# A change to a kernel

A Trainium2 kernel in Tile for eight cores. Each change is traced through the code before it is run; then its result is given, and at the end why.

## The inputs

From the reference program:

~~~python
kernel_name = 'mk_flamingo_gated_d1_seqx_r4_226f30'
~~~

The reference program's inputs, by name, type and shape, before any split over the cores:

~~~text
x: bfloat16 [4, 512, 256]
ctx_1024: bfloat16 [4, 512, 256]
fside_BxSx3_0: bfloat16 [4, 512, 3]
g_xattn: bfloat16 [1]
g_ffn: bfloat16 [1]
L0_xattn_Wq: bfloat16 [256, 256]
L0_xattn_bq: bfloat16 [256]
L0_xattn_Wk: bfloat16 [256, 256]
L0_xattn_bk: bfloat16 [256]
L0_xattn_Wv: bfloat16 [256, 256]
L0_xattn_bv: bfloat16 [256]
L0_xattn_Wo: bfloat16 [256, 256]
L0_xattn_bo: bfloat16 [256]
L0_xattn_dist_emb: bfloat16 [33, 16]
L0_ffn_gate_w: bfloat16 [16, 256]
L0_ffn_w1: bfloat16 [16, 256, 128]
L0_ffn_w3: bfloat16 [16, 256, 128]
L0_ffn_w2: bfloat16 [16, 128, 256]
~~~

## The kernel

This version passes the check below.

~~~python
import concourse.bass as bass
import concourse.tile as tile
from concourse import mybir
from concourse.masks import make_identity
BF = mybir.dt.bfloat16
F32 = mybir.dt.float32
ACT = mybir.ActivationFunctionType
OP = mybir.AluOpType
AXL = mybir.AxisListType
I32 = mybir.dt.int32
U16 = mybir.dt.uint16
ET = mybir.EngineType
AX = ("core_a", "core_b")
TBASE = 2178
BINS = [(5.0 * b / 32) ** 2 for b in range(33)]
def input_shard_spec():
    return {
        "x": (AX, "hbm", None),
        "ctx_1024": (AX, None, None),
        "fside_BxSx3_0": (AX, None, None),
    }
def kernel(tc, ins, outs):
    nc = tc.nc
    x_d, ctx_d, pos_d = ins["x"][0], ins["ctx_1024"][0], ins["fside_BxSx3_0"][0]
    emb_d = ins["L0_xattn_dist_emb"]
    out_d = outs[0]
    PE, V, S, G = nc.tensor, nc.vector, nc.scalar, nc.gpsimd
    with tc.sbuf_pool(name="c", bufs=1) as cp, \
         tc.sbuf_pool(name="w", bufs=2) as wk, \
         tc.psum_pool(name="big", bufs=2) as pb, \
         tc.psum_pool(name="sml", bufs=2) as ps, \
         tc.psum_pool(name="acc", bufs=2) as pa, \
         tc.manual_schedule():
        def T(shape, dt=BF, name=None):
            return cp.tile(shape, dt, name=name)
        def PS(dt=F32, name="p"):
            return ps.tile([128, 512], dt, tag="s", name=name)
        def PA(dt=F32, name="p"):
            return pa.tile([128, 512], dt, tag="a", name=name)
        xt = T([128, 2, 256], name="xt")
        cx = T([128, 4, 256], name="cx")
        wts = {n: T([128, 2, 256], name=n) for n in ("Wq", "Wk", "Wv", "Wo")}
        bcol = {n: T([128, 2], name=n) for n in ("bk", "bq", "bv")}
        bo = T([1, 256], name="bo")
        em = T([128, 33, 16], name="em")
        bkr = T([1, 256], name="bkr")
        posk = T([128, 4, 3], name="posk")
        gts = T([128, 2], name="gts")
        gw = T([16, 256], name="gw")
        w1 = T([128, 16, 2, 128], name="w1")
        w3 = T([128, 16, 2, 128], name="w3")
        w2 = T([128, 16, 256], name="w2")
        def ldw(eng, n):
            eng.dma_start(out=wts[n][:], in_=ins["L0_xattn_" + n].rearrange("(o p) n -> p o n", p=128))
        nc.scalar.dma_start(out=xt[:], in_=x_d.rearrange("(t p) d -> p t d", p=128))
        ldw(nc.scalar, "Wk")
        pid = nc.sync.partition_id()
        half = pid % 2
        cv = ctx_d.rearrange("(t p) d -> p t d", p=128)
        nc.sync.dma_start(out=cx[:, 0:2], in_=cv[:, bass.ds(half * 2, 2)])
        ldw(nc.sync, "Wq")
        nc.sync.dma_start(out=cx[:, 2:4], in_=cv[:, bass.ds(2 - half * 2, 2)])
        pv = pos_d.rearrange("(t p) c -> p t c", p=128)
        nc.sync.dma_start(out=posk[:, 0:2], in_=pv[:, bass.ds(half * 2, 2)])
        nc.sync.dma_start(out=posk[:, 2:4], in_=pv[:, bass.ds(2 - half * 2, 2)])
        ldw(nc.sync, "Wv")
        ldw(nc.sync, "Wo")
        nc.sync.dma_start(out=gts[:, 0:1], in_=ins["g_xattn"][:].partition_broadcast(128))
        nc.sync.dma_start(out=gts[:, 1:2], in_=ins["g_ffn"][:].partition_broadcast(128))
        nc.sync.dma_start(out=bkr[:], in_=ins["L0_xattn_bk"].rearrange("(o p) -> o p", o=1))
        nc.sync.dma_start(out=bo[:], in_=ins["L0_xattn_bo"].rearrange("(o p) -> o p", o=1))
        nc.sync.dma_start(out=gw[:], in_=ins["L0_ffn_gate_w"][:, :])
        for c in range(2):
            e = slice(c * 8, c * 8 + 8)
            nc.sync.dma_start(out=w1[:, e], in_=ins["L0_ffn_w1"][e].rearrange("e (p o) i -> p e o i", o=2))
            nc.sync.dma_start(out=w3[:, e], in_=ins["L0_ffn_w3"][e].rearrange("e (p o) i -> p e o i", o=2))
            nc.sync.dma_start(out=w2[:, e], in_=ins["L0_ffn_w2"][e].rearrange("e i h -> i e h"))
        wz = T([128, 256], name="wz")
        V.memset(wz[:], 0.0)
        ones = T([1, 128], name="ones")
        V.memset(ones[:], 1.0)
        mhalf = T([128, 2], F32, name="mhalf")
        V.memset(mhalf[:], -0.5)
        idf = T([128, 128], F32, name="idf")
        make_identity(nc, idf[:])
        idb = T([128, 128], name="idb")
        V.tensor_copy(idb[:], idf[:])
        VA = T([128, 4, 16, 17], name="VA")
        G.memset(VA[:, :, :, 16:17], 1.0)
        hmask = T([128, 4], F32, name="hmask")
        V.tensor_reduce(hmask[:], idf[:].rearrange("p (c h d) -> p h c d", c=2, d=16), AXL.XY, OP.add)
        M4 = T([128, 4, 128], name="M4")
        for n in ("bk", "bq", "bv"):
            nc.gpsimd.dma_start(out=bcol[n][:], in_=ins["L0_xattn_" + n].rearrange("(o p) -> p o", p=128))
        nc.gpsimd.dma_start(out=em[:], in_=emb_d[:, :].partition_broadcast(128))
        G.tensor_copy(M4[:], hmask[:].unsqueeze(2).to_broadcast([128, 4, 128]))
        atw = T([1, 1], F32, name="atw")
        S.activation(atw[:], ones[0:1, 0:1], ACT.Exp)
        warm = pb.tile([128, 2, 512], F32, tag="b", name="warm")
        def heat(n, dst=None):
            for _ in range(n):
                PE.matmul(warm[:, 0, 0:256] if dst is None else dst, wz[:, 0:128], wz[:], start=True, stop=True)
        heat(16)
        st = T([128, 2, 6], F32, name="st")
        mv1 = T([128, 2, 2], F32, name="mv1")
        rs1 = T([128, 2], F32, name="rs1")
        def ln1(t):
            V.bn_stats(st[:, t, :], xt[:, t, :])
            V.bn_aggr(mv1[:, t, :], st[:, t, :])
            V.tensor_scalar(rs1[:, t:t + 1], mv1[:, t, 1:2], 1e-5, None, OP.add)
            G.tensor_tensor(rs1[:, t:t + 1], rs1[:, t:t + 1], mhalf[:, 0:1], OP.pow)
        ln1(0)
        ln1(1)
        pk9 = T([128, 4, 9], name="pk9")
        pq9 = T([128, 2, 9], name="pq9")
        G.memset(pk9[:, :, 6:9], 1.0)
        G.memset(pq9[:, :, 3:6], 1.0)
        thr = T([128, 34], F32, name="thr")
        G.iota(thr[:], [[1, 34]], base=0, channel_multiplier=0, allow_small_or_imprecise_dtypes=True)
        G.tensor_tensor(thr[:], thr[:], thr[:], OP.mult)
        G.tensor_scalar(thr[:], thr[:], 25.0 / 1024, None, OP.mult)
        G.memset(thr[:, 33:34], 3e38)
        sx = T([128, 2, 2, 16], F32, name="sx")
        G.memset(sx[:], -60.0)
        VAg = T([128, 2, 16, 17], name="VAg")
        G.memset(VAg[:], 1.0)
        gl = T([128, 6], F32, name="gl")
        G.memset(gl[:], 0.0)
        oneb = T([128, 1], name="oneb")
        G.memset(oneb[:], 1.0)
        onec = T([128, 1], F32, name="onec")
        G.memset(onec[:], 1.0)
        psq = T([128, 4, 3], F32, name="psq")
        n2 = T([128, 4], F32, name="n2")
        def pos_rows():
            G.tensor_tensor(psq[:], posk[:, :, 0:3], posk[:, :, 0:3], OP.mult)
            G.tensor_tensor(n2[:], psq[:, :, 0], psq[:, :, 1], OP.add)
            G.tensor_tensor(n2[:], n2[:], psq[:, :, 2], OP.add)
            G.tensor_scalar(n2[:], n2[:], 1.0 - 2.0 ** -18, None, OP.mult)
            G.tensor_copy(pk9[:, :, 0:3], posk[:, :, 0:3])
            G.tensor_scalar(pq9[:, :, 0:3], posk[:, 0:2, 0:3], -2.0, None, OP.mult)
            for i in range(3):
                G.tensor_copy(pk9[:, :, 3 + i], n2[:])
                if i < 2:
                    G.tensor_tensor(n2[:], n2[:], pk9[:, :, 3 + i], OP.subtract)
            G.tensor_copy(pq9[:, :, 6:9], pk9[:, 0:2, 3:6])
        pos_rows()
        xh = T([128, 2, 256], name="xh")
        cT = T([128, 2, 512], name="cT")
        KT = T([128, 2, 512], name="KT")
        xT = T([128, 2, 256], name="xT")
        qs = T([128, 2, 256], name="qs")
        Qe = T([128, 2, 4, 256], name="Qe")
        bqf = T([128, 2], F32, name="bqf")
        tpc, kps, tpxs, qps, vps = {}, {}, {}, {}, {}
        def ctx_T_pe(hb):
            tp = tpc[hb] = PS(BF, "tpc") if hb == 0 else PA(BF, "tpc")
            for o in range(2):
                for k in range(2):
                    PE.transpose(tp[:, o * 256 + k * 128:o * 256 + (k + 1) * 128],
                                 cx[:, hb * 2 + k, o * 128:(o + 1) * 128], idb[:])
        def ctx_T_ev(hb):
            (V.tensor_copy if hb == 0 else S.copy)(cT[:, :, hb * 256:(hb + 1) * 256], tpc[hb][:].rearrange("p (o k) -> p o k", o=2))
        def k_pe(hb):
            kp = kps[hb] = PA(F32, "kp") if hb == 0 else PS(F32, "kp")
            for f in range(2):
                for o in range(2):
                    PE.matmul(kp[:, f * 256:(f + 1) * 256], wts["Wk"][:, o, f * 128:(f + 1) * 128],
                              cT[:, o, hb * 256:(hb + 1) * 256],
                              start=(f == 0 and o == 0), stop=(o == 1), skip_group_check=True)
        def k_ev(hb):
            ks = slice(hb * 256, (hb + 1) * 256)
            for f in range(2):
                src = kps[hb][:, f * 256:(f + 1) * 256]
                if hb == 0:
                    S.activation(KT[:, f, ks], src, ACT.Identity, bias=bcol["bk"][:, f:f + 1])
                else:
                    V.tensor_scalar(KT[:, f, ks], src, bkf[:, f:f + 1], None, OP.add)
        def xh_dve(t):
            V.tensor_scalar(xh[:, t, :], xt[:, t, :], mv1[:, t, 0:1], rs1[:, t:t + 1], OP.subtract, OP.mult)
        def x_T_pe(t):
            tp = tpxs[t] = PS(BF, "tpx")
            for o in range(2):
                PE.transpose(tp[:, o * 128:(o + 1) * 128], xh[:, t, o * 128:(o + 1) * 128], idb[:])
        def x_T_ev(t):
            V.tensor_copy(xT[:, :, t * 128:(t + 1) * 128], tpxs[t][:, 0:256].rearrange("p (o q) -> p o q", o=2))
        def q_pe(t):
            qp = qps[t] = PS(F32, "qp")
            for f in range(2):
                for o in range(2):
                    PE.matmul(qp[:, f * 128:(f + 1) * 128], wts["Wq"][:, o, f * 128:(f + 1) * 128],
                              xT[:, o, t * 128:(t + 1) * 128],
                              start=(f == 0 and o == 0), stop=(o == 1), skip_group_check=True)
        def q_ev(t, f):
            q = slice(t * 128, (t + 1) * 128)
            V.tensor_scalar(qs[:, f, q], qps[t][:, f * 128:(f + 1) * 128], bqf[:, f:f + 1], 0.25, OP.add, OP.mult)
            (G if t else V).tensor_tensor(Qe[:, f, :, q], qs[:, f, q].unsqueeze(1).to_broadcast([128, 4, 128]), M4[:], OP.mult)
        def v_pe(kb):
            vp = vps[kb] = PS(F32, "vp")
            for o in range(2):
                PE.matmul(vp[:, 0:256], cT[:, o, kb * 128:(kb + 1) * 128], wts["Wv"][:, o, :], start=(o == 0), stop=(o == 1))
        def v_ev(kb):
            V.tensor_copy(VA[:, kb, :, 0:16], vps[kb][:, 0:256].rearrange("p (h d) -> p h d", d=16))
        xh_dve(0)
        ctx_T_pe(0)
        ctx_T_ev(0)
        x_T_pe(0)
        x_T_ev(0)
        bkf = T([128, 2], F32, name="bkf")
        V.tensor_copy(bqf[:], bcol["bq"][:])
        f0 = T([128, 16], F32, name="f0")
        f0b = T([128, 16], name="f0b")
        Fd = T([128, 16, 128], name="Fd")
        k_pe(0)
        k_ev(0)
        q_pe(0)
        q_ev(0, 0)
        xh_dve(1)
        heat(1)
        ctx_T_pe(1)
        G.tensor_sub(f0[:], em[:, 0, :], em[:, 32, :])
        S.activation(f0b[:], f0[:], ACT.Exp)
        G.affine_select(Fd[:], f0b[:].unsqueeze(2).to_broadcast([128, 16, 128]), [[0, 16], [1, 128]],
                        OP.is_equal, 1.0, base=0, channel_multiplier=-1)
        pT = T([9, 6, 128], name="pT")
        cand = [T([128, 2, 2, 128], name="cand%d" % i) for i in range(2)]
        cnt = T([128, 2, 2], F32, name="cnt")
        ncand = T([1, 2], F32, name="ncand")
        ncandi = T([1, 3], I32, name="ncandi")
        nps = {}
        def near_T():
            tp = ps.tile([128, 1024], BF, tag="s", name="tpn")
            for i in range(6):
                src = pk9[:, i, :] if i < 4 else pq9[:, i - 4, :]
                PE.transpose(tp[0:9, i * 128:(i + 1) * 128], src, idb[:])
            V.tensor_copy(pT[:].rearrange("p a q -> p (a q)"), tp[0:9, 0:768])
        def near_d2(i):
            np_ = nps[i] = PS(F32, "nd")
            for k in range(2):
                PE.matmul(np_[:, k * 256:(k + 1) * 256], pT[:, i * 2 + k, :], pT[:, 4:6, :].rearrange("p a q -> p (a q)"),
                          start=(k == 0), stop=True, skip_group_check=True)
        def near_c(i):
            for qb in range(2):
                V.tensor_scalar(cand[i][:, :, qb, :], nps[i][:].rearrange("p (k a q) -> p k a q", k=2, a=2)[:, :, qb, :],
                                25.0, None, OP.is_lt, OP.add, accum_out=cnt[:, i, qb:qb + 1])
        def near_n():
            tp = PS(F32, "nn")
            PE.matmul(tp[0:1, 0:4], onec[:], cnt[:].rearrange("p i a -> p (i a)"), start=True, stop=True)
            V.tensor_copy(ncand[:], tp[0:1, 0:2])
            V.scalar_tensor_tensor(ncand[:], ncand[:], -128.0, tp[0:1, 2:4], OP.add, OP.add)
            V.tensor_scalar(ncandi[:, 0:2], ncand[:], 0.0, None, OP.max)
            V.scalar_tensor_tensor(ncandi[:, 2:3], ncand[:, 0:1], 0.0, ncand[:, 1:2], OP.max, OP.add)
        ex2 = T([128, 2, 2, 16], F32, name="ex2")
        def near_fix(qb):
            q = slice(qb * 128, (qb + 1) * 128)
            V.tensor_tensor(cand[0][:, qb, qb, :], cand[0][:, qb, qb, :], idb[:], OP.subtract)
            gp = PS(F32, "gp")
            for kb in range(4):
                c = cand[kb // 2][:, kb % 2, qb, :]
                for o in range(2):
                    PE.matmul(gp[:, o * 128:(o + 1) * 128], cx[:, kb, o * 128:(o + 1) * 128], c,
                              start=(kb == 0 and o == 0), stop=False, skip_group_check=True)
                PE.matmul(gp[:, 256:259], c, posk[:, kb, :], start=False, stop=(kb == 3), skip_group_check=True)
                PE.matmul(gp[:, 259:260], c, oneb[:], start=False, stop=(kb == 3), skip_group_check=True)
            pg = wk.tile([128, 4], F32, name="pg", bufs=1)
            V.tensor_copy(pg[:], gp[:, 256:260])
            cg = wk.tile([128, 2, 128], BF, name="cg", bufs=1)
            V.tensor_copy(cg[:].rearrange("p o q -> p (o q)"), gp[:, 0:256])
            kv = PS(F32, "kv")
            PE.matmul(kv[:, 0:256], ones[:], bkr[:], start=True, stop=False, skip_group_check=True)
            for o in range(2):
                PE.matmul(kv[:, 0:256], cg[:, o, :], wts["Wk"][:, o, :], start=False, stop=(o == 1), skip_group_check=True)
            for o in range(2):
                PE.matmul(kv[:, 256:512], cg[:, o, :], wts["Wv"][:, o, :], start=False, stop=(o == 1), skip_group_check=True)
            qr = PS(BF, "qr")
            for f in range(2):
                PE.transpose(qr[:, f * 128:(f + 1) * 128], qs[:, f, q], idb[:])
            kr = wk.tile([128, 256], BF, name="kr", bufs=1)
            V.tensor_copy(kr[:], kv[:, 0:256])
            V.tensor_copy(VAg[:, qb, :, 0:16], kv[:, 256:512].rearrange("p (h d) -> p h d", d=16))
            pr = wk.tile([128, 16, 16], F32, name="pr", bufs=1)
            V.tensor_tensor(pr[:].rearrange("p h d -> p (h d)"), kr[:], qr[:, 0:256], OP.mult)
            V.tensor_reduce(sx[:, qb, 1, :], pr[:], AXL.X, OP.add)
            G.tensor_scalar(gl[:, 4 + qb:5 + qb], pg[:, 3:4], 1.5, -1000.0, OP.is_gt, OP.mult)
            far = wk.tile([128, 1], F32, name="far", bufs=1)
            G.tensor_scalar(far[:], pg[:, 3:4], 0.5, 1e30, OP.is_lt, OP.mult)
            df = wk.tile([128, 3], F32, name="df", bufs=1)
            G.tensor_tensor(df[:], pg[:, 0:3], posk[:, qb, 0:3], OP.subtract)
            dd = wk.tile([128, 1], F32, name="dd", bufs=1)
            dq = wk.tile([128, 3], F32, name="dq", bufs=1)
            G.tensor_tensor(dq[:], df[:], df[:], OP.mult)
            G.tensor_tensor(dd[:], dq[:, 0:1], dq[:, 1:2], OP.add)
            G.tensor_tensor(dd[:], dd[:], dq[:, 2:3], OP.add)
            G.tensor_tensor(dd[:], dd[:], far[:], OP.add)
            ge = wk.tile([128, 34], F32, name="ge", bufs=1)
            G.tensor_scalar(ge[:], thr[:], dd[:], None, OP.is_le)
            oh = wk.tile([128, 33], F32, name="oh", bufs=1)
            G.tensor_tensor(oh[:], ge[:, 0:33], ge[:, 1:34], OP.subtract)
            eo = wk.tile([128, 33, 16], F32, name="eo", bufs=1)
            G.tensor_tensor(eo[:], em[:], oh[:].unsqueeze(2).to_broadcast([128, 33, 16]), OP.mult)
            n = 33
            while n > 1:
                m = n // 2
                G.tensor_tensor(eo[:, 0:m], eo[:, 0:m], eo[:, n - m:n], OP.add)
                n -= m
            G.tensor_copy(sx[:, qb, 0, :], eo[:, 0, :])
            G.tensor_tensor(sx[:, qb, 0, :], sx[:, qb, 0, :], em[:, 32, :], OP.subtract)
            G.tensor_tensor(sx[:, qb, 0, :], sx[:, qb, 0, :], sx[:, qb, 1, :], OP.add)
        ld = lambda i: nc.values_load(ncandi[0:1, i:i + 1], engines=[ET.PE, ET.DVE, ET.Pool], min_val=0, max_val=1 << 18)
        regs = {}
        def near_ld():
            regs[2] = ld(2)
        def near_if():
            with tc.If(regs[2] > 0):
                for qb in range(2):
                    with tc.If(ld(qb) > 0):
                        near_fix(qb)
        cor = T([128, 2, 16, 17], F32, name="cor")
        lim = T([128, 2, 16], F32, name="lim")
        def near_ex(qb):
            S.activation(ex2[:, qb].rearrange("p a h -> p (a h)"), sx[:, qb].rearrange("p a h -> p (a h)"), ACT.Exp)
        def near_cor(qb):
            df = wk.tile([128, 16], F32, name="cdf")
            V.tensor_tensor(df[:], ex2[:, qb, 0, :], ex2[:, qb, 1, :], OP.subtract)
            V.tensor_tensor(cor[:, qb], VAg[:, qb], df[:].unsqueeze(2).to_broadcast([128, 16, 17]), OP.mult)
            V.tensor_scalar(lim[:, qb], ex2[:, qb, 1, :], 0.25, 1e-25, OP.mult, OP.max)
        ctx_T_ev(1)
        q_ev(0, 1)
        V.tensor_copy(bkf[:], bcol["bk"][:])
        k_pe(1)
        P = {(qb, kb): T([128, 16, 128], name="P%d%d" % (qb, kb)) for qb in range(2) for kb in range(4)}
        op = {}
        tg = T([128, 2], F32, name="tg")
        gwT = T([128, 2, 16], F32, name="gwT")
        KB = {0: (1, 0, 2, 3), 1: (1, 0, 2, 3)}
        def dec(n):
            return n // 8, KB[n // 8][n // 2 % 4], n % 2
        def scores(n):
            qb, kb, j = dec(n)
            q = slice(qb * 128, (qb + 1) * 128)
            k = slice(kb * 128, (kb + 1) * 128)
            sp = pb.tile([128, 8, 128], F32, tag="b", name="sp")
            for c in range(2):
                rows = slice(c * 64, c * 64 + 64)
                PE.matmul(sp[:, c * 4:c * 4 + 4, :], KT[rows, j, k], Qe[rows, j, :, q], start=True, stop=True)
            return sp
        def exps(n, sp):
            qb, kb, j = dec(n)
            S.activation(P[qb, kb][:, j * 8:j * 8 + 8, :], sp[:], ACT.Exp)
        def dmul(n):
            qb, kb, j = dec(n)
            if qb == kb:
                t = P[qb, kb][:, j * 8:j * 8 + 8, :]
                (V if j else G).tensor_tensor(t, t, Fd[:, j * 8:j * 8 + 8, :], OP.mult)
        def av(n):
            qb, kb, j = dec(n)
            first = qb not in op
            if first:
                op[qb] = PA(F32, "op%d" % qb)
            ov = op[qb][:, 0:272].rearrange("p (h d) -> p h d", d=17)
            for h in range(j * 8, j * 8 + 8):
                PE.matmul(ov[:, h, :], P[qb, kb][:, h, :], VA[:, kb, h, :],
                          start=(first and h == j * 8), stop=(n % 8 >= 6), skip_group_check=True)
        x1 = T([128, 2, 256], F32, name="x1")
        x2T = T([128, 2, 256], name="x2T")
        sT = T([16, 256], name="sT")
        mine = [T([128, 256 + 8 * t], name="mine%d" % t) for t in range(2)]
        every = [T([128, 8, 256 + 8 * t], name="every%d" % t) for t in range(2)]
        unsafe = T([128, 1], F32, name="unsafe")
        unsafei = T([1, 1], I32, name="unsafei")
        bb = T([1, 256], name="bb")
        rsum = T([128, 2], F32, name="rsum")
        def post(qb, main=True):
            q = slice(qb * 128, (qb + 1) * 128)
            ov = op[qb][:, 0:272].rearrange("p (h d) -> p h d", d=17)
            if main:
                oc = wk.tile([128, 16, 17], F32, name="oc")
                V.tensor_tensor(oc[:], ov, cor[:, qb], OP.add)
                ov = oc[:]
            rec = wk.tile([128, 16], F32, name="rec")
            V.reciprocal(rec[:], ov[:, :, 16])
            at = wk.tile([128, 16, 16], BF, name="at")
            V.tensor_tensor(at[:], ov[:, :, 0:16], rec[:].unsqueeze(2).to_broadcast([128, 16, 16]), OP.mult)
            yield "at"
            if main:
                ok = wk.tile([128, 16], F32, name="ok")
                V.scalar_tensor_tensor(ok[:], ov[:, :, 16], 1.0, lim[:, qb], OP.mult, OP.is_gt, accum_out=gl[:, qb:qb + 1])
                V.tensor_scalar(ok[:], ov[:, :, 16], 1e25, None, OP.is_lt, OP.add, accum_out=gl[:, 2 + qb:3 + qb])
            tp = PS(BF, "tpa")
            aT = wk.tile([128, 2, 128], BF, name="aT")
            for o in range(2):
                PE.transpose(tp[:, o * 128:(o + 1) * 128], at[:].rearrange("p h d -> p (h d)")[:, o * 128:(o + 1) * 128], idb[:])
            V.tensor_copy(aT[:].rearrange("p o q -> p (o q)"), tp[:, 0:256])
            yield "aT"
            pp = PS(F32, "pp")
            PE.matmul(pp[:, 0:256], ones[:], bb[:], start=True, stop=False)
            for o in range(2):
                PE.matmul(pp[:, 0:256], aT[:, o, :], wts["Wo"][:, o, :], start=False, stop=(o == 1))
            V.scalar_tensor_tensor(x1[:, qb, :], pp[:, 0:256], tg[:, 0:1], xt[:, qb, :], OP.mult, OP.add)
            st = wk.tile([128, 6], F32, name="l2st")
            mv = wk.tile([128, 2], F32, name="l2mv")
            rs = wk.tile([128, 1], F32, name="l2rs")
            V.bn_stats(st[:], x1[:, qb, :])
            V.bn_aggr(mv[:], st[:])
            V.tensor_scalar(rs[:], mv[:, 1:2], 1e-5, None, OP.add)
            G.tensor_tensor(rs[:], rs[:], mhalf[:, 0:1], OP.pow)
            yield "rs"
            xf = wk.tile([128, 256], F32, name="xf")
            V.tensor_scalar(xf[:], x1[:, qb, :], mv[:, 0:1], rs[:], OP.subtract, OP.mult)
            yield "xf"
            tp = PS(F32, "tpf")
            for o in range(2):
                PE.transpose(tp[:, o * 128:(o + 1) * 128], xf[:].rearrange("p (a o) -> p o a", o=2)[:, o, :], idf[:])
            tv = tp[:, 0:256].rearrange("p (o t) -> p o t", o=2)
            V.tensor_copy(x2T[:, :, q], tv)
            xfT = wk.tile([128, 2, 128], F32, name="xfT")
            if qb == 0:
                V.tensor_copy(xfT[:], tv)
            else:
                S.copy(xfT[:], tv)
            yield "x2T"
            lp = PS(F32, "lp")
            for o in range(2):
                PE.matmul(lp[:, 0:16], xfT[:, o, :], gwT[:, o, :], start=(o == 0), stop=(o == 1))
            yield "lp"
            m8 = wk.tile([128, 8], F32, name="m8")
            V.max(m8[:], lp[:, 0:16])
            lg = wk.tile([128, 16], F32, name="lg")
            V.tensor_copy(lg[:], lp[:, 0:16])
            nm = wk.tile([128, 1], F32, name="nm")
            V.tensor_scalar(nm[:], m8[:, 0:1], -0.5, None, OP.mult)
            ex = wk.tile([128, 16], F32, name="ex")
            th = wk.tile([128, 16], F32, name="th")
            S.activation(th[:], lg[:], ACT.Tanh, bias=nm[:], scale=0.5)
            V.memset(m8[:, 4:8], 3e38)
            mr = wk.tile([128, 16], F32, name="mr")
            V.match_replace(mr[:], m8[:], lg[:], -3e38)
            V.tensor_tensor(mr[:], mr[:], lg[:], OP.is_lt)
            yield "ex"
            sc = wk.tile([128, 16], BF, name="sc")
            sm = wk.tile([128, 1], F32, name="sm")
            den = wk.tile([128, 16], F32, name="den")
            V.tensor_scalar(den[:], th[:], -1.0, 1.0, OP.mult, OP.add)
            V.scalar_tensor_tensor(ex[:], th[:], 1.0, mr[:], OP.add, OP.mult)
            V.reciprocal(den[:], den[:])
            V.scalar_tensor_tensor(sc[:], ex[:], 1.0, den[:], OP.mult, OP.mult, accum_out=sm[:])
            yield "sc"
            tp = PS(BF, "tps")
            PE.transpose(tp[0:16, 0:128], sc[:], idb[:])
            V.tensor_copy(sT[:, q], tp[0:16, 0:128])
            V.reciprocal(sm[:], sm[:])
            V.tensor_tensor(rsum[:, qb:qb + 1], sm[:], tg[:, 1:2], OP.mult)
            yield "sT"
        def flag():
            V.memset(mine[1][:, 257:264], 0.0)
            V.tensor_reduce(unsafe[:], gl[:], AXL.X, OP.add)
            V.tensor_scalar(mine[1][:, 256:257], unsafe[:], 63.5, None, OP.is_lt)
        yp = {}
        gt, mm, aa = {}, {}, {}
        def gu(qb, blk, parts):
            q = slice(qb * 128, (qb + 1) * 128)
            if 0 in parts:
                gt[qb, blk] = pb.tile([128, 2, 512], F32, tag="b", name="gu")
            t = gt[qb, blk]
            for part in parts:
                b, w = ((0, w1), (1, w3))[part // 2]
                for j in (part % 2 * 2, part % 2 * 2 + 1):
                    for o in range(2):
                        PE.matmul(t[:, b, j * 128:(j + 1) * 128], w[:, blk * 4 + j, o, :], x2T[:, o, q],
                                  start=(j == 0 and o == 0), stop=(o == 1), skip_group_check=True)
            if 3 in parts:
                m = mm[qb, blk] = wk.tile([128, 512], BF, name="m", bufs=4)
                S.activation(m[:], t[:, 0, :], ACT.Silu)
        def mu(qb, blk):
            m2 = wk.tile([128, 512], BF, name="m2", bufs=6)
            V.tensor_tensor(m2[:], mm[qb, blk][:], gt[qb, blk][:, 1, :], OP.mult)
            mm[qb, blk] = m2
        sbp = {}
        def sb(qb, blk):
            q = slice(qb * 128, (qb + 1) * 128)
            t = sbp[qb, blk] = PS(F32, "sb")
            for j in range(4):
                e = blk * 4 + j
                PE.matmul(t[:, j * 128:(j + 1) * 128], idb[0:16, e:e + 1].to_broadcast([16, 128]), sT[:, q],
                          start=(j == 0), stop=True, skip_group_check=True)
        def ms(qb, blk, how):
            a = aa[qb, blk] = wk.tile([128, 512], BF, name="a", bufs=4)
            if how == "dve":
                V.tensor_tensor(a[:], mm[qb, blk][:], sbp[qb, blk][:], OP.mult)
                return
            sc = wk.tile([128, 512], BF, name="sbs")
            S.copy(sc[:], sbp[qb, blk][:])
            (G if how == "pool" else V).tensor_tensor(a[:], mm[qb, blk][:], sc[:], OP.mult)
        def dn(qb, blk):
            if blk == 0:
                yp[qb] = PA(F32, "yp%d" % qb)
            for j in range(4):
                e = blk * 4 + j
                PE.matmul(yp[qb][:, 0:256], aa[qb, blk][:, j * 128:(j + 1) * 128], w2[:, e, :], start=(e == 0), stop=(e == 15))
        def fin(qb):
            V.scalar_tensor_tensor(mine[qb][:, 0:256], yp[qb][:, 0:256], rsum[:, qb:qb + 1], x1[:, qb, :], OP.mult, OP.add)
        sps = {0: scores(0)}
        gps = {}
        def gate_pe():
            tp = gps[0] = PS(BF, "tpg")
            for o in range(2):
                PE.transpose(tp[:, o * 16:(o + 1) * 16], gw[:].rearrange("e (a o) -> e o a", o=2)[:, o, :], idb[0:16, 0:16])
            V.tensor_copy(gwT[:].rearrange("p o e -> p (o e)"), tp[:, 0:32])
        def bias_pe():
            tp = PS(F32, "tpb")
            PE.matmul(tp[0:1, 0:256], ones[:, 0:1], bo[:], start=True, stop=False)
            for o in range(2):
                PE.matmul(tp[0:1, 0:256], bcol["bv"][:, o:o + 1], wts["Wo"][:, o, :], start=False, stop=(o == 1))
            V.tensor_copy(bb[:], tp[0:1, 0:256])
        def go(g, upto):
            for tag in g:
                if tag == upto:
                    return
        def hot(qb, k):
            for _ in range(k):
                PE.matmul(op[qb][:, 272:512], wz[:, 0:128], wz[:, 0:240], start=False, stop=True, skip_group_check=True)
        def hot0(k):
            for _ in range(k):
                PE.matmul(op[0][:, 272:512], wz[:, 0:128], wz[:, 0:240], start=False, stop=True, skip_group_check=True)
        p0, p1 = post(0), post(1)
        diag = {m for m in range(16) if dec(m)[0] == dec(m)[1]}
        L = lambda f, *a: (lambda: f(*a))
        steps = {
            0: [L(k_ev, 1), L(v_pe, 1), L(v_ev, 1)],
            1: [L(v_pe, 0), L(v_ev, 0), L(x_T_pe, 1), L(x_T_ev, 1)],
            2: [L(dmul, 2), L(av, 0), L(near_T), L(q_pe, 1), L(q_ev, 1, 0), L(q_ev, 1, 1)],
            3: [L(av, 1), L(dmul, 3), L(near_d2, 0), L(v_pe, 2), L(v_ev, 2)],
            4: [L(near_d2, 1), L(near_c, 0), L(hot0, 1)],
            5: [L(v_pe, 3), L(near_c, 1), L(v_ev, 3), L(av, 3), L(av, 4)],
            6: [L(near_n), L(av, 2), L(av, 5), L(hot, 0, 1)],
            7: [L(av, 6), lambda: S.activation(tg[:], gts[:], ACT.Tanh), L(hot, 0, 1), L(near_ld)],
            8: [L(dmul, 8), L(near_if), L(av, 7), L(hot, 0, 1)],
            9: [L(bias_pe), L(near_ex, 0), L(near_ex, 1), L(near_cor, 0), L(dmul, 9), L(gate_pe), L(hot, 0, 1)],
            10: [L(go, p0, "at"), L(av, 9), L(hot, 1, 2)],
            11: [L(near_cor, 1), L(av, 8), L(av, 10), L(go, p0, "aT"), L(hot, 1, 1)],
            12: [L(go, p0, "rs"), L(av, 11), L(hot, 1, 2)],
            13: [L(av, 12), L(go, p0, "xf"), L(hot, 1, 2)],
            14: [L(go, p0, "x2T"), L(av, 13), L(hot, 1, 1)],
            15: [L(go, p0, "lp"), L(av, 14), L(hot, 1, 1)],
        }
        for n in range(16):
            if n + 1 < 16:
                sps[n + 1] = scores(n + 1)
            exps(n, sps[n])
            for f in steps[n]:
                f()
        av(15)
        go(p1, "at")
        gu(0, 0, (0, 1))
        go(p1, "aT")
        gu(0, 0, (2, 3))
        go(p0, "ex")
        go(p1, "rs")
        gu(0, 1, (0, 1, 2, 3))
        mu(0, 0)
        go(p1, "xf")
        go(p0, "sc")
        gu(0, 2, (0, 1))
        go(p1, "x2T")
        flag()
        mu(0, 1)
        go(p0, "sT")
        gu(0, 2, (2, 3))
        go(p1, "lp")
        sb(0, 0)
        ms(0, 0, "pool")
        go(p1, "ex")
        gu(0, 3, (0, 1, 2, 3))
        mu(0, 2)
        sb(0, 1)
        ms(0, 1, "pool")
        go(p1, "sc")
        gu(1, 0, (0, 1, 2, 3))
        go(p1, "sT")
        mu(0, 3)
        dn(0, 0)
        sb(0, 2)
        ms(0, 2, "pool")
        gu(1, 1, (0, 1, 2, 3))
        mu(1, 0)
        dn(0, 1)
        sb(0, 3)
        ms(0, 3, "pool")
        sb(1, 0)
        ms(1, 0, "dve")
        gu(1, 2, (0, 1, 2, 3))
        mu(1, 1)
        dn(0, 2)
        sb(1, 1)
        ms(1, 1, "dve")
        gu(1, 3, (0, 1, 2, 3))
        mu(1, 2)
        dn(0, 3)
        fin(0)
        dn(1, 0)
        sb(1, 2)
        ms(1, 2, "dve")
        mu(1, 3)
        dn(1, 1)
        sb(1, 3)
        ms(1, 3, "dve")
        dn(1, 2)
        dn(1, 3)
        fin(1)
        def dense():
            posk2 = T([16, 96], name="posk2")
            posq2 = T([32, 24], name="posq2")
            half2 = nc.sync.partition_id() % 2
            kv = pos_d.rearrange("(a b) c -> a (b c)", a=16)
            nc.sync.dma_start(out=posk2[0:8], in_=kv[bass.ds(half2 * 8, 8), :])
            nc.sync.dma_start(out=posk2[8:16], in_=kv[bass.ds(8 - half2 * 8, 8), :])
            nc.sync.dma_start(out=posq2[:], in_=pos_d.rearrange("(a b) c -> a (b c)", a=64)[bass.ds(half2 * 32, 32), :])
            emb = T([33, 16], name="emb")
            nc.sync.dma_start(out=emb[:], in_=emb_d[:, :])
            pq_ps = PS(F32, "pq_ps")
            pqx = T([32, 3, 8, 16], name="pqx")
            V.tensor_copy(pqx[:], posq2[:].rearrange("a (g c) -> a c g", c=3).unsqueeze(3).to_broadcast([32, 3, 8, 16]))
            pkx = T([16, 6, 8, 16], name="pkx")
            for i in range(2):
                V.tensor_copy(pkx[:, i * 3:i * 3 + 3],
                              posk2[:].rearrange("a (p s c) -> a s c p", s=2, c=3)[:, i].unsqueeze(2).to_broadcast([16, 3, 8, 16]))
            embx = T([33, 8, 16], name="embx")
            V.tensor_copy(embx[:], emb[:].unsqueeze(1).to_broadcast([33, 8, 16]))
            for c in range(3):
                PE.matmul(pq_ps[:, c * 32:(c + 1) * 32], pqx[:, c].rearrange("a g p -> a (g p)"), idb[0:32, 0:32],
                          start=(c == 0), stop=True, skip_group_check=True)
            for c in range(3):
                for i in range(2):
                    o = 96 + (c * 2 + i) * 16
                    PE.matmul(pq_ps[:, o:o + 16], pkx[:, i * 3 + c].rearrange("a g p -> a (g p)"), idb[0:16, 0:16],
                              start=False, stop=True, skip_group_check=True)
            pqk = T([128, 192], F32, name="pqk")
            V.tensor_copy(pqk[:], pq_ps[:, 0:192])
            embr = PS(F32, "embr")
            PE.matmul(embr[:, 0:33], embx[:].rearrange("a g p -> a (g p)"), idb[0:33, 0:33], start=True, stop=True)
            table = T([128, 6536], name="table")
            V.memset(table[:], 0.0)
            tv = table[:, TBASE:TBASE + 2178].rearrange("p (a b s) -> p a b s", a=33, s=2)
            eb = T([128, 33], F32, name="eb")
            V.tensor_copy(eb[:], embr[:, 0:33])
            V.tensor_copy(tv[:, :, :, 0], eb[:].unsqueeze(2).to_broadcast([128, 33, 33]))
            V.tensor_copy(tv[:, :, :, 1], eb[:].unsqueeze(1).to_broadcast([128, 33, 33]))
            ones16 = T([16, 128], name="ones16")
            V.memset(ones16[:], 1.0)
            idperm = idb[:].rearrange("p (g h) -> p h g", h=16)
            mx = T([128, 16, 128], F32, name="mx")
            nmd = T([16, 16, 128], name="nmd")
            def bias(qg):
                acc = wk.tile([128, 8, 32], F32, name="dacc", bufs=1)
                d = wk.tile([128, 8, 32], F32, name="dd2", bufs=1)
                y = wk.tile([128, 8, 2, 16], F32, name="dy", bufs=1)
                V.memset(acc[:], 0.0)
                V.memset(y[:], 0.0)
                for c in range(3):
                    V.tensor_tensor(d[:], pqk[:, c * 32 + qg * 8:c * 32 + qg * 8 + 8].unsqueeze(2).to_broadcast([128, 8, 32]),
                                    pqk[:, 96 + c * 32:96 + c * 32 + 32].unsqueeze(1).to_broadcast([128, 8, 32]), OP.subtract)
                    V.tensor_tensor(d[:], d[:], d[:], OP.mult)
                    V.tensor_tensor(acc[:], acc[:], d[:], OP.add)
                yf = y[:].rearrange("p a b c -> p a (b c)")
                for b in range(1, 33):
                    V.scalar_tensor_tensor(yf, acc[:], BINS[b], yf, OP.is_ge, OP.add)
                t0 = wk.tile([128, 8, 16], F32, name="dt0", bufs=1)
                V.tensor_scalar(t0[:], y[:, :, 0, :], 66.0, float(TBASE), OP.mult, OP.add)
                idx = wk.tile([128, 4, 8, 4], U16, name="didx")
                for kb in range(4):
                    V.scalar_tensor_tensor(idx[:, kb], y[:, :, 1, kb * 4:kb * 4 + 4], 2.0, t0[:, :, kb * 4:kb * 4 + 4], OP.mult, OP.add)
                for kb in range(4):
                    g = wk.tile([128, 1024], BF, name="gat%d_%d" % (qg % 2, kb), bufs=1)
                    G.indirect_copy(g[:].rearrange("p (i e) -> p i e", e=2), table[:].rearrange("p (i e) -> p i e", e=2),
                                    idx[:, kb].rearrange("p a b -> p (a b)"), i_know_this_is_slow=True)
                    gat[qg, kb] = g
            hm8 = T([128, 8], F32, name="hm8")
            V.tensor_reduce(hm8[:], idf[:].rearrange("p (h d) -> p h d", d=16), AXL.X, OP.add)
            Q8 = T([128, 2, 8, 256], name="Q8")
            for f in range(2):
                for h in range(8):
                    V.tensor_scalar(Q8[:, f, h, :], qs[:, f, :], hm8[:, h:h + 1], None, OP.mult)
            gat = {}
            for qb in range(2):
                for qg in range(qb * 2, qb * 2 + 2):
                    bias(qg)
                op[qb] = PA(F32, "opd")
                ov = op[qb][:, 0:272].rearrange("p (h d) -> p h d", d=17)
                for rnd in range(2):
                    for kb in range(4):
                        Pt = P[qb, kb]
                        for w in range(2):
                            sp = pb.tile([128, 2, 512], F32, tag="b", name="spd")
                            for b in range(2):
                                q0 = qb * 128 + (w * 2 + b) * 32
                                qg, r0 = q0 // 64, (q0 % 64) // 8
                                for r in range(4):
                                    PE.matmul(sp[:, b, :].rearrange("p (h q) -> p h q", q=32)[:, :, r * 8:(r + 1) * 8],
                                              gat[qg, kb][:, (r0 + r) * 128:(r0 + r + 1) * 128], idperm,
                                              start=(r == 0), stop=False, skip_group_check=True)
                                if rnd:
                                    PE.matmul(sp[:, b, :], ones16[:], nmd[:, :, (w * 2 + b) * 32:(w * 2 + b) * 32 + 32],
                                              start=False, stop=False, skip_group_check=True)
                                for f in range(2):
                                    PE.matmul(sp[:, b, f * 256:f * 256 + 256].rearrange("p (h q) -> p h q", q=32),
                                              KT[:, f, kb * 128:(kb + 1) * 128], Q8[:, f, :, q0:q0 + 32],
                                              start=False, stop=True, skip_group_check=True)
                            spv = sp[:].rearrange("p b (h q) -> p b h q", q=32)
                            cols = slice(w * 64, w * 64 + 64)
                            if rnd:
                                S.activation(Pt[:, :, cols].rearrange("p h (b q) -> p b h q", b=2), spv, ACT.Exp)
                            else:
                                mv = mx[:, :, cols].rearrange("p h (b q) -> p b h q", b=2)
                                if kb == 0:
                                    V.tensor_copy(mv, spv)
                                else:
                                    V.tensor_tensor(mv, mv, spv, OP.max)
                        if rnd:
                            for h in range(16):
                                PE.matmul(ov[:, h, :], Pt[:, h, :], VA[:, kb, h, :], start=(kb == 0 and h == 0), stop=(kb == 3),
                                          skip_group_check=True)
                    if not rnd:
                        nm = wk.tile([128, 16], F32, name="dnm", bufs=1)
                        for g4 in range(4):
                            tp = PS(F32, "tmx")
                            for h in range(4):
                                PE.transpose(tp[:, h * 128:(h + 1) * 128], mx[:, g4 * 4 + h, :], idf[:])
                            V.tensor_reduce(nm[:, g4 * 4:g4 * 4 + 4], tp[:].rearrange("p (h k) -> p h k", h=4), AXL.X, OP.max)
                        nmb = wk.tile([128, 16], BF, name="dnmb", bufs=1)
                        V.tensor_scalar(nmb[:], nm[:], -1.0, None, OP.mult)
                        tp = PS(BF, "tnm")
                        PE.transpose(tp[0:16, 0:128], nmb[:], idb[:])
                        V.tensor_tensor(nmd[:], tp[0:16, 0:128].unsqueeze(1).to_broadcast([16, 16, 128]),
                                        idb[0:16, 0:16].unsqueeze(2).to_broadcast([16, 16, 128]), OP.mult)
                for _ in post(qb, main=False):
                    pass
                for blk in range(4):
                    gu(qb, blk, (0, 1, 2, 3))
                    mu(qb, blk)
                    sb(qb, blk)
                    ms(qb, blk, "dve")
                    dn(qb, blk)
                fin(qb)
        def send(every):
            with tc.collective(replica_groups=[list(range(8))], shared_outs=[e[:] for e in every], sems=2) as cc:
                for t in range(2):
                    cc.remote_dma_broadcast_einops(every[t][:], mine[t][:], remote_sem=cc.sems[t], repeat="R p f -> S p R f")
                    cc.wait_inc(cc.sems[t], 16, acquire=[every[t][:]])
            for t in range(2):
                nc.sync.dma_start(out=out_d.rearrange("b (h t p) d -> t p (b h) d", h=2, p=128)[t], in_=every[t][:, :, 0:256])
        send(every)
        V.tensor_reduce(unsafe[:], every[1][:, :, 256], AXL.X, OP.add)
        tp = PS(F32, "gd")
        PE.matmul(tp[0:1, 0:1], onec[:], unsafe[:], start=True, stop=True)
        V.tensor_copy(unsafei[:], tp[0:1, 0:1])
        rvu = nc.values_load(unsafei[0:1, 0:1], min_val=0, max_val=1 << 16)
        with tc.If(rvu > 0):
            dense()
            send(every)
~~~

## The check

Each version is built for the chip and then run in the instruction-level simulator with its race detector on. The run must end, and the outputs must be finite and agree with the reference within bounds. A version can fail by a data race, a semaphore race, a deadlock, NaN or inf, wrong values, a read of memory that it has not written, or a refusal by the build. The simulator fills memory that was never written with NaN and refuses most reads of bytes that still belong to an earlier tile. Tile gives a tile its slot at its first write; tiles of one tag take their slots in the order in which the code first writes them, while other ready work may be reordered; a deadlock over slots is found when the kernel is built.

## Change 1, to the kernel above

~~~diff
--- before.py
+++ after.py
@@ -216,12 +216,8 @@
         q_pe(0)
         q_ev(0, 0)
         xh_dve(1)
-        heat(1)
         ctx_T_pe(1)
-        G.tensor_sub(f0[:], em[:, 0, :], em[:, 32, :])
-        S.activation(f0b[:], f0[:], ACT.Exp)
-        G.affine_select(Fd[:], f0b[:].unsqueeze(2).to_broadcast([128, 16, 128]), [[0, 16], [1, 128]],
-                        OP.is_equal, 1.0, base=0, channel_multiplier=-1)
+        heat(5)
         pT = T([9, 6, 128], name="pT")
         cand = [T([128, 2, 2, 128], name="cand%d" % i) for i in range(2)]
         cnt = T([128, 2, 2], F32, name="cnt")
@@ -325,11 +321,15 @@
             V.tensor_tensor(cor[:, qb], VAg[:, qb], df[:].unsqueeze(2).to_broadcast([128, 16, 17]), OP.mult)
             V.tensor_scalar(lim[:, qb], ex2[:, qb, 1, :], 0.25, 1e-25, OP.mult, OP.max)
         ctx_T_ev(1)
+        V.tensor_sub(f0[:], em[:, 0, :], em[:, 32, :])
+        S.activation(f0b[:], f0[:], ACT.Exp)
+        G.affine_select(Fd[:], f0b[:].unsqueeze(2).to_broadcast([128, 16, 128]), [[0, 16], [1, 128]],
+                        OP.is_equal, 1.0, base=0, channel_multiplier=-1)
         q_ev(0, 1)
         V.tensor_copy(bkf[:], bcol["bk"][:])
-        k_pe(1)
         P = {(qb, kb): T([128, 16, 128], name="P%d%d" % (qb, kb)) for qb in range(2) for kb in range(4)}
         op = {}
+        started, heated = set(), set()
         tg = T([128, 2], F32, name="tg")
         gwT = T([128, 2, 16], F32, name="gwT")
         KB = {0: (1, 0, 2, 3), 1: (1, 0, 2, 3)}
@@ -354,8 +354,9 @@
                 (V if j else G).tensor_tensor(t, t, Fd[:, j * 8:j * 8 + 8, :], OP.mult)
         def av(n):
             qb, kb, j = dec(n)
-            first = qb not in op
-            if first:
+            first = qb not in started
+            started.add(qb)
+            if qb not in op:
                 op[qb] = PA(F32, "op%d" % qb)
             ov = op[qb][:, 0:272].rearrange("p (h d) -> p h d", d=17)
             for h in range(j * 8, j * 8 + 8):
@@ -500,6 +501,7 @@
         def fin(qb):
             V.scalar_tensor_tensor(mine[qb][:, 0:256], yp[qb][:, 0:256], rsum[:, qb:qb + 1], x1[:, qb, :], OP.mult, OP.add)
         sps = {0: scores(0)}
+        k_pe(1)
         gps = {}
         def gate_pe():
             tp = gps[0] = PS(BF, "tpg")
@@ -520,6 +522,9 @@
             for _ in range(k):
                 PE.matmul(op[qb][:, 272:512], wz[:, 0:128], wz[:, 0:240], start=False, stop=True, skip_group_check=True)
         def hot0(k):
+            if 0 not in op:
+                op[0] = PA(F32, "op0")
+                heated.add(0)
             for _ in range(k):
                 PE.matmul(op[0][:, 272:512], wz[:, 0:128], wz[:, 0:240], start=False, stop=True, skip_group_check=True)
         p0, p1 = post(0), post(1)
@@ -527,21 +532,21 @@
         L = lambda f, *a: (lambda: f(*a))
         steps = {
             0: [L(k_ev, 1), L(v_pe, 1), L(v_ev, 1)],
-            1: [L(v_pe, 0), L(v_ev, 0), L(x_T_pe, 1), L(x_T_ev, 1)],
+            1: [L(v_pe, 0), L(v_ev, 0), L(x_T_pe, 1), L(x_T_ev, 1), L(hot0, 1)],
             2: [L(dmul, 2), L(av, 0), L(near_T), L(q_pe, 1), L(q_ev, 1, 0), L(q_ev, 1, 1)],
             3: [L(av, 1), L(dmul, 3), L(near_d2, 0), L(v_pe, 2), L(v_ev, 2)],
-            4: [L(near_d2, 1), L(near_c, 0), L(hot0, 1)],
+            4: [L(near_d2, 1), L(near_c, 0), L(hot0, 2)],
             5: [L(v_pe, 3), L(near_c, 1), L(v_ev, 3), L(av, 3), L(av, 4)],
-            6: [L(near_n), L(av, 2), L(av, 5), L(hot, 0, 1)],
-            7: [L(av, 6), lambda: S.activation(tg[:], gts[:], ACT.Tanh), L(hot, 0, 1), L(near_ld)],
-            8: [L(dmul, 8), L(near_if), L(av, 7), L(hot, 0, 1)],
+            6: [L(near_n), L(av, 2), L(av, 5), L(hot, 0, 2)],
+            7: [L(av, 6), lambda: S.activation(tg[:], gts[:], ACT.Tanh), L(hot, 0, 2), L(near_ld)],
+            8: [L(dmul, 8), L(near_if), L(av, 7), L(hot, 0, 2)],
             9: [L(bias_pe), L(near_ex, 0), L(near_ex, 1), L(near_cor, 0), L(dmul, 9), L(gate_pe), L(hot, 0, 1)],
             10: [L(go, p0, "at"), L(av, 9), L(hot, 1, 2)],
             11: [L(near_cor, 1), L(av, 8), L(av, 10), L(go, p0, "aT"), L(hot, 1, 1)],
             12: [L(go, p0, "rs"), L(av, 11), L(hot, 1, 2)],
             13: [L(av, 12), L(go, p0, "xf"), L(hot, 1, 2)],
-            14: [L(go, p0, "x2T"), L(av, 13), L(hot, 1, 1)],
-            15: [L(go, p0, "lp"), L(av, 14), L(hot, 1, 1)],
+            14: [L(go, p0, "x2T"), L(av, 13), L(hot, 1, 2)],
+            15: [L(go, p0, "lp"), L(av, 14), L(hot, 1, 2)],
         }
         for n in range(16):
             if n + 1 < 16:
~~~

### Trace

1. Hunks in the diff's order.
 - Hunk 1: `heat(1)` before `ctx_T_pe(1)` becomes `heat(5)` after it (bank of `warm`, tag "b"). The `f0`/`f0b`/`Fd` chain leaves this place.
 - Hunk 2: the chain returns after `ctx_T_ev(1)`, with the subtraction now on VectorE. `k_pe(1)` (tag "s") leaves, and sets `started`, `heated` appear.
 - Hunk 3: `av` takes `first` from `started` and creates `op[qb]` (tag "a") only if it is absent.
 - Hunk 4: `k_pe(1)` comes after `sps = {0: scores(0)}`.
 - Hunk 5: `hot0` may create `op[0]`.
 - Hunk 6: `L(hot0, 1)` joins step 1, and several heating counts rise from 1 to 2.

2. `heat(5)`. Does it touch a tile already retired? `warm` is the first "b" tile and `scores(0)` takes the second slot. `scores(1)` takes `warm`'s slot and is emitted in loop trip n=0, after all heat calls. The matmuls write `warm[:, 0, 0:256]` with `start=True`, from `wz`, which `V.memset(wz[:], 0.0)` fills. Nothing reads `warm`, so the extra count leaves values alone.

3. The `f0` chain. `V.tensor_sub(f0[:], em[:, 0, :], em[:, 32, :])` has two SBUF inputs, both starting at partition 0, so there is no split-quadrant pair. The output is fp32 [128,16] in SBUF, which is legal on VectorE. `em` comes from a GpSimd DMA issued far earlier. ScalarE then writes `f0b`, and GpSimd writes `Fd`. The first reader of `Fd` is `dmul(2)`, in step 2: dec(2) gives qb=0, kb=0, j=0, and it runs on GpSimd after the `affine_select`. `Fd` is complete before it is needed. The S order is `ctx_T_ev(1)` (copy), then Exp; neither waits on anything later.

4. `k_pe(1)` moved behind `scores(0)`. Does `scores(0)` need it? dec(0) = (0, 1, 0), which reads `KT[rows, 0, 128:256]`. Those columns are in `ks` 0:256, written by `k_ev(0)`. `Qe[rows, 0, :, 0:128]` comes from `q_ev(0, 0)`. Neither comes from half 1. `scores(1)` reads `KT[:, 1, 128:256]` and the j=1 part of `Qe` from `q_ev(0, 1)`, which precedes it. The first use of half 1 is n=4 (kb=2), emitted in trip 3; `k_ev(1)` is in step 0.

5. Tag "s" order: tpc0 (slot 0), tpx0 (1), qp0 (0), kp1 (1), vp1 (0). kp1 waits for `x_T_ev(0)`. vp1 waits for `q_ev(0, 1)`, which is emitted earlier on VectorE. Nothing with tag "s" lies between the old and the new place of `k_pe(1)`, so the order is the same as before and no cycle arises. `bkf` is written before `k_ev(1)` reads it.

6. Tag "a" order: kp0 (slot 0), tpc1 (slot 1), op0 (slot 0), op1, yp0, yp1. op0's first write moves from `av(0)` in step 2 to `hot0(1)` in step 1. The slot frees once ScalarE finishes the two `k_ev(0)` activations, which were emitted before the loop. PE waits on something already queued elsewhere, so no deadlock, and the release orders the bank's reader before the new writer.

7. What does that first write do? `PE.matmul(op[0][:, 272:512], wz[:, 0:128], wz[:, 0:240], start=False, stop=True, skip_group_check=True)`. Before the change every `hot0`/`hot` on `op[0]` followed `av(0)`, whose `start=True` cleared the bank's bits, so the first heating matmul overwrote. Now no `start=True` has been issued in this tile.

8. Which bits hold in that bank? `k_pe(0)` wrote kp0 with `start=(f == 0 and o == 0)`: one clear at the first matmul, then f=0 wrote columns 0:256 and f=1 wrote 256:512. All 512 columns have their bit set over 128 partitions. ScalarE reads do not change bits. As the Trainium skill's PSUM page states, a matmul without `first_mm` accumulates where the bit is set. So columns 272:512 are read, zero is added, and they are written back: 240 fp32 columns of kp0's f=1 half are read through tile op0.

9. Does a line close this? A clear of the bits or a write of these columns would have to stand between `k_ev(0)` and step 1. tpc1 is in the other slot, and `scores` and `v_pe` use other tags. `heated.add(0)` records the creation, but no line reads `heated`, so `start` is never raised for the first heating matmul. `skip_group_check=True` only concerns the group check. The accumulation is a read of bytes that op0 has not written and that still hold kp0's data, which the simulator refuses.

10. Would the values be harmed otherwise? `av(0)` has `first = qb not in started`, true at n=0, so `start` at h=0 clears the bank and the rest of columns 0:272 overwrite. `post` reads only 0:272. Later `hot` calls in columns 272:512 find clear bits and overwrite, then add zero. The outputs would be unaffected; the only exposure is the stale accumulate itself.

11. For qb=1: `av(9)` is not the creator; step 9's printed lists hold no `av` for qb=1, and step 10 runs `av(9)` before `hot(1, 2)`. `started` lacks 1, so `start=True` falls at h=8 (j=1), and `op[1]` is created there. `av(8)` comes later with `start=False`, onto clear bits in other columns. In `dense`, `op[qb]` is set anew and its own `start` is used; `av` is not called there. The raised counts in steps 4, 6, 7, 8, 14 and 15 all follow a start in their bank.

12. Weighing: the moves of `k_pe(1)`, `f0` and `heat` hold, and slots and values hold. The one fault is that `hot0(1)` in step 1 accumulates into a fresh tile over kp0's set bits, on every schedule and before any output. The forecast is a refused read of an earlier tile's data. The remaining doubt is whether an accumulating matmul is counted as such a read, since nothing consumes the result; if it is not, the version passes.

Verdict before the run: it reads memory that it has not written, or goes out of bounds (chance of passing: 39 in 100).

### Result

The version read memory that it had not written, or went out of bounds.

~~~text
concourse.bass_interp.WorkerFailure: Worker process crashed during simulation: 1 (exit code 1), 2 (exit code 1), 3 (exit code 1), 4 (exit code 1), 5 (exit code 1), 6 (exit code 1), 7 (exit code 1), 8 (exit code 1)
Worker 1 raised RuntimeError: Attempt to read data for psum tensor op0_354 (id: 14) accessed memory that's potentially conflicting with
- kp_260 (line 39, id: 4)
(The other workers' errors are in this exception's `raised`, and on stderr.)
~~~

## Trying a fix

Step 9 found this fault. The message's `op0_354` is the tile that `hot0(1)` creates in step 1, and `kp_260`, from line 39 (the return of `PA`), is kp0 in the same "a" slot. The creating matmul needs `start=True`; the other printed `hot` calls follow a start.

~~~diff
--- before.py
+++ after.py
@@ -525,7 +525,7 @@
             if 0 not in op:
                 op[0] = PA(F32, "op0")
+            for _ in range(k):
+                PE.matmul(op[0][:, 272:512], wz[:, 0:128], wz[:, 0:240], start=0 not in started | heated, stop=True, skip_group_check=True)
                 heated.add(0)
-            for _ in range(k):
-                PE.matmul(op[0][:, 272:512], wz[:, 0:128], wz[:, 0:240], start=False, stop=True, skip_group_check=True)
         p0, p1 = post(0), post(1)
         diag = {m for m in range(16) if dec(m)[0] == dec(m)[1]}
~~~

The first heating matmul now clears kp0's bits and overwrites columns 272:512, so nothing stale is read. `av(0)` still starts at its first head and clears the bank again; the heating result it cuts off is only zeros that nobody reads, and later heating overwrites and then adds zero. Slots and order are unchanged. What remains is a fault elsewhere in the moved lines that the crash hid, which the trace did not find. Chance of passing: 90 in 100.

The patched version passed the check.

The run confirms the forecast; the patched version was not run on a chip. The patch cures the fault: the first heating matmul in op0 overwrites columns 272:512 instead of adding to them. The set `heated`, which nothing read before, is now read together with `started`. Step 1 issues one heating matmul and `av(0)` fills `started` before step 4, so in this schedule `started` alone would give the same starts; `heated` would matter only if step 1 issued more than one. No wait is added, and nothing of the change is given up. No other printed `hot` call comes before the start in its tile.

## Why change 1 failed

The deciding rule is on the Trainium skill's PSUM page: without `first_mm`, a matmul adds where the bit is set. Before the change, `av(0)` with `start=True` was the first write of op0.

Only the checker objects: `post` reads columns 0:272, and `av(0)` clears the whole bank's bits, after which its products and those of `av(1)` overwrite those columns, so on a chip the stale sum in 272:512 reaches no output (not run).

The trace in hindsight. The forecast was right, by the real cause. Steps 7 to 9 decided it, and step 10 correctly found the outputs untouched. One clause of step 11 is false: "`av(9)` is not the creator". Step 10 of the schedule runs `av(9)` first for qb=1 and it creates `op[1]`, as step 11 itself goes on to say; the forecast does not rest on it. The result settles the doubt in step 12: the simulator does count an accumulating matmul as a read of the earlier tile, even though nothing consumes the sum. The patched version passed with the moves of `k_pe(1)`, the `f0` chain and `heat` in place, which agrees with steps 2 to 6.

To carry over. When a filler matmul with `start=False` is moved to be the first write of a rotated PSUM tile, check which bits the slot's earlier tile left set. Where they are set on the columns it writes, the old data must be kept out of the sum, most simply by `start=True` on the first matmul in the new tile.
